# A change to a kernel

A Trainium2 kernel in raw Bass. Each change is traced through the code before it is run; then its result is given, and at the end why.

## The inputs

From the reference program:

~~~python
kernel_name = 'mk_lm_tower_d1_tok_ids2048_r4_e46c6d'
~~~

The reference program's inputs, by name, type and shape:

~~~text
x: int32 [16, 256]
L0_tok_emb_table: float32 [128, 512]
L0_tok_norm_weight: float32 [512]
L0_tok_proj_weight: float32 [512, 512]
L0_attn_Wq: float32 [512, 512]
L0_attn_Wk: float32 [512, 512]
L0_attn_Wv: float32 [512, 512]
L0_attn_Wo: float32 [512, 512]
L0_attn_gamma: float32 [32]
L0_attn_beta: float32 [32]
L0_ffn_SU_ug: float32 [512]
L0_ffn_SU_dp: float32 [2048]
L0_ffn_Wscale_ug: float32 [4096]
L0_ffn_Wscale_dp: float32 [512]
L0_ffn_W_up: float32 [2048, 512]
L0_ffn_W_gate: float32 [2048, 512]
L0_ffn_W_down: float32 [512, 2048]
~~~

## The kernel

This version passes the check below. Parts that the changes do not touch are left out, as marked.

~~~python
from contextlib import ExitStack
import concourse.bass as bass
from concourse import mybir
ALU = mybir.AluOpType
ACT = mybir.ActivationFunctionType
AX = mybir.AxisListType
F32 = mybir.dt.float32
F16 = mybir.dt.float16
I32 = mybir.dt.int32
U32 = mybir.dt.uint32
P = 128
SLOTS = 32
# ... lines 13 to 25 left out
DOWN_SQUARES = (4, 3, 3, 2, 2, 2)
# ... lines 27 to 30 left out
HADA_BESIDE = (11, 12, 13, 14, 15, 16, 16, 17, 17, 18, 18, 19, 19, 20, 21, 22)
DOWN_ORDER = (3, 2, 0, 1)
SUMS_AT = (4, 8, 12, 15)
ROWS_AT = (17, 19, 21, 23)
WO_AT = (18, 20, 22, 24)
X_LOW_AT = (20, 22, 24, 26)
X_MIX_AT = (23, 25, 27, 29)
FETCH_AT = {0: ((1, 0), (1, 1)), 1: ((1, 2), (1, 3)), 3: ((2, 0), (2, 1)), 4: ((2, 2), (2, 3)),
            7: ((3, 0), (3, 1)), 8: ((3, 2), (3, 3))}
NEXT_AT = (12, 14, 18, 25)
HEADS_AT0 = (4, 8, 12, 16)
O_AT0 = (5, 9, 13, 16)
O_FLIP_AT0 = (6, 10, 14, 17)
# ... lines 44 to 50 stand in the diff
B11, B21, B22, T1, T2, T3, T4 = range(7)
def units_before(s):
    return [UNIT_AT.index(s)] if s in UNIT_AT else []
def units_beside(s):
    return [TURNED + 2 * s, TURNED + 2 * s + 1] if s < UNITS_BESIDE else []
def down_squares(s):
    first = sum(DOWN_SQUARES[:s])
    return range(first, first + DOWN_SQUARES[s]) if s < len(DOWN_SQUARES) else ()
def down_splits(s):
    return [v for v in range(16) if SPLIT_BESIDE[v] == s]
def down_hadas(s):
    return [v for v in range(16) if HADA_BESIDE[v] == s]
def fetched(n, q, m):
    if q == 0:
        return 0, 4 * (n - 2) + m
    return 1 + m, 3 * (n - 2) + q - 1
def by_matmul(n):
    return isinstance(n, int) and n < 2
def later(n, slots):
# ... lines 70 to 75 stand in the diff
    return isinstance(n, int) and n == 0
def tower(nc, x, emb, norm_w, proj_w, wq, wk, wv, wo, gamma, beta, su_ug, su_dp, wsc_ug, wsc_dp,
          w_up, w_gate, w_down, c_square, c_half, c_column, out):
    VOCAB, D = emb.shape
    BATCH, SEQ = x.shape
    DH = gamma.shape[0]
    H = D // DH
    INTER = w_up.shape[0]
    DC = D // P
    FT = INTER // P
    T = 512
    NB = BATCH * SEQ // T
    QUADS = H // 4
# ... lines 89 to 92 left out
    assert VOCAB == P and SEQ == 256 and D == 512 and DH == 32 and FT == 16 and T == 2 * SEQ
# ... lines 94 to 101 left out
    with ctx:
# ... lines 103 to 107 left out
        att_tables = [nc.dram_tensor(f"att_table{q}", [VOCAB, 8 * P], F16, kind="Internal").ap() for q in range(QUADS)]
        products = nc.dram_tensor("products", [FT, P, 2 * 7 * 2 * P], F16, kind="Internal").ap()
        products_in = products.rearrange("f p (l c) -> p f l c", l=2)
# ... lines 111 to 113 left out
        val = sb("val", [P, 2, H, DH + 1], F16)
# ... lines 115 to 125 left out
        oT = sb("oT", [P, QUADS, 2, T], F16)
# ... lines 127 to 142 left out
        wide = sb("wide", [P, D])
# ... lines 144 to 180 left out
        nw_col, gamma_col, beta_col = cnt[:, 192:196], cnt[:, 196:197], cnt[0:DH, 197:198]
        prm, nw_rows = wide[0:52, 0:128], wide[64:68, 0:128]
# ... lines 183 to 185 left out
        beta_rows = late[0:DH, 0:512]
# ... lines 187 to 189 left out
        held = [wg[:, o:o + 3584].rearrange("p (l q k f) -> p l q k f", l=2, q=7, k=2) for o in HELD_AT]
# ... lines 191 to 211 left out
        banks = [ctx.enter_context(nc.psum_tensor(f"bank{i}", [P, 512], F32)) for i in range(8)]
# ... lines 213 to 216 left out
        HEADS = [banks[6 + i][:, 0:8 * (DH + 1)].rearrange("p (i d) -> p i d", d=DH + 1) for i in range(2)]
        WIDE_HEADS = [banks[4 + m][:, 0:8 * (DH + 1)].rearrange("p (j l d) -> p j l d", j=4, l=2) for m in range(4)]
# ... lines 219 to 230 left out
        ids_land idc_land hrow_land stored
# ... lines 232 to 236 left out
        gu_ss gu_rn gu_pow gu_scaled turned st_diag st_scaled st_hi st_lo st_low turn_land0 turn_land1 turn_land2
# ... lines 238 to 241 left out
        heads_ready den_done rden_done vl_copied o_summed o_done oh_done ol_done o_flipped oT_done
        wo_ready h1_done bn_done mv_done ve_done rstd_done xs_done xa_done xm_done xh_done xl_done
        flip_ready xc_done xhada_ready xThi_done xT_done
        direct_stored sums_stored chain_ready p3_ready seen corner_done xt_done
        gate_ready up_ready silu_done a_done ah_done al_done y_ready y_done y_last_done""".split()
        S = {n: sem(n) for n in names}
# ... lines 248 to 277 left out
        def p_pair(n, h):
            if by_matmul(n):
                return p16_odd if first(n) and h // 4 % 2 else p16
            return PB[h // 4 % 2]
        def feeding(b, f):
            return FT * b + (f - 2 * FT)
# ... lines 284 to 290 left out
        def staged_low(f):
            return UNITS - TURNED + f + 1
# ... lines 293 to 299 left out
        def _(sp):
# ... lines 301 to 307 left out
            def gu_load(n):
                w, g = (w_up if n % 2 else w_gate), n // 2
                rows_of_tile = w[512 * g:512 * g + 512, :].rearrange("(i p) d -> p i d", p=P)
                nc.sync.dma_start(raw[n], rows_of_tile).then_inc(S[f"gu_land{n}"], 16)
# ... lines 312 to 325 left out
            sp.wait_ge(S["qk_ready"], 1)
            down_load(0)
            sp.wait_ge(S["qk_ready"], 2)
            down_load(1)
            def load_ids_rows(n):
                sp.wait_ge(S["c_land"], 16)
                sp.wait_ge(S["onehotT_ready"], n)
                nc.sync.dma_start(ids_b[:, :], x_rows[n:n + 1, :].broadcast_to([P, T])).then_inc(S["ids_land"], 16)
            def store_tables():
                sp.wait_ge(S["a_lo"], 4)
                for q in range(QUADS):
                    nc.sync.dma_start(att_tables[q].rearrange("t (l h v) -> t l h v", l=2, v=P),
                                      att[:, :, 4 * q:4 * q + 4, :]).then_inc(S["tab_stored"], 16)
            def load_gather_ids(n):
                sp.wait_ge(S["c_land"], 16)
                nc.sync.dma_start(ids_p[:, :], x_cols[n, :, :]).then_inc(S["idp_land"], 16)
            def p_turn(n, q, m):
                way, g = fetched(n, q, m)
                sp.wait_ge(S[f"pg_land{way}"], 16 * g + 16)
                if n == 2 and q == 0 and m == 0:
                    sp.wait_ge(S["tab_stored"], 64)
                    sp.wait_ge(S["picked"], 2 * H)
                if n == 2 and q == 1 and m == 0:
                    sp.wait_ge(S["heads_ready"], 2 * QUADS)
                elif m == 0 and (n, q) != (2, 0):
                    sp.wait_ge(S["heads_ready"], QUADS * n + q - 1)
                nc.sync.dma_start_transpose(PB[q % 2][:, :, :, m * P:(m + 1) * P].rearrange("p l j t -> p (l j) t"),
                                            stages[way]).then_inc(S[f"pt_land{way}"], 16)
            def load_ids_columns(n):
                sp.wait_ge(S["c_land"], 16)
                sp.wait_ge(S["hrow_land"], 64 * n)
                nc.sync.dma_start(ids_c[:, :], x_cols[n, :, :]).then_inc(S["idc_land"], 16)
            def unit_turn(x):
                if x < UNITS:
                    sp.wait_ge(S["st_low"], x - TURNED + 1)
                else:
                    sp.wait_ge(S["st_lo"], x - UNITS + TURNED + 1)
                nc.sync.dma_start_transpose(unit_home(x), stage_of(x).rearrange("p l d -> p (l d)"))\
                    .then_inc(turning(x), 16)
            def o_turn(n, q):
                if q == 0:
                    sp.wait_ge(S["wo_ready"], 4 * n)
                sp.wait_ge(S["ol_done"], QUADS * n + q + 1)
                nc.sync.dma_start_transpose(oT[:, q, :, :].rearrange("p l (m t) -> p (l m) t", t=P),
                                            o16.rearrange("p l d -> p (l d)")).then_inc(S["oT_land"], 16)
            def x_turn(n, m):
                sp.wait_ge(S["xl_done"], 4 * n + m + 1)
                sp.wait_ge(S["xhada_ready"], 4 * n + m)
                nc.sync.dma_start_transpose(xn16.rearrange("p (k t) -> p k t", t=P),
                                            x16.rearrange("p l d -> p (l d)")).then_inc(S["xn_land"], 16)
            def store(b, m):
                sp.wait_ge(S["c_land"], 16)
                if m < 3:
                    sp.wait_ge(S["y_done"], 3 * b + m + 1)
# ... lines 380 to 385 stand in the diff
            def first_block():
                for s in range(SUMS_AT[3] + 1):
                    for x in units_beside(s) + [UNITS + v for v in down_splits(s)]:
                        unit_turn(x)
                    if s in (13, 15):
                        p_turn(2, 0, (s - 13) // 2)
                    if s - 1 in SUMS_AT:
                        o_turn(1, SUMS_AT.index(s - 1))
                last_unit_turns(16)
                o_turn(1, 3)
                last_unit_turns(17)
                p_turn(2, 0, 2)
                for m in range(4):
                    x_turn(1, m)
                p_turn(2, 0, 3)
                load_ids_columns(2)
                for m in range(4):
                    store(0, m)
            def block_io(b, n):
                for q in range(QUADS):
                    for m in range(4):
                        if q < 3:
                            p_turn(n, q + 1, m)
                        elif n < NB - 1 and m < 2:
# ... lines 410 to 416 stand in the diff
                for m in range(4):
# ... lines 418 to 426 stand in the diff
            load_gather_ids(2)
# ... lines 428 to 433 stand in the diff
            sp.wait_ge(S["h_stored"], 16)
        @block.gpsimd
        def _(pool):
            steps = [0]
            def link(ins):
                steps[0] += 1
                ins.then_inc(S["pool_step"], 1)
                pool.wait_ge(S["pool_step"], steps[0])
            link(nc.gpsimd.memset(mhalf[:, :], -0.5))
            link(nc.gpsimd.memset(centre, 0.0))
            for j in range(4):
                r = slice(DH * j, DH * j + DH)
                last = nc.gpsimd.memset(centre[r, DH * j:DH * j + DH], -1.0 / DH)
# ... lines 447 to 476 left out
            def unit_low(x):
                pool.wait_ge(S["st_hi"], x + 1)
                nc.gpsimd.tensor_tensor(stage_of(x)[:, 1, :], unit_raw(x), stage_of(x)[:, 0, :], ALU.subtract)\
                    .then_inc(S["st_low"], 1)
# ... lines 481 to 496 left out
                if not (n == 2 and (q == 1 or q == 0 and m == 0)):
                    pool.wait_ge(S[f"pt_land{way}"], 16 * g)
                nc.gpsimd.indirect_dma_start(stages[way], None, att_tables[q],
                                             bass.IndirectOffsetOnAxis(ids_p[:, m:m + 1].bitcast(U32), axis=0))\
                    .then_inc(S[f"pg_land{way}"], 16)
            def fetch(n, s):
                for q, m in FETCH_AT.get(s, ()) if n > 1 else ():
                    gather(n, q, m)
                if s in NEXT_AT and n < NB - 1:
                    gather(n + 1, 0, NEXT_AT.index(s))
            def head_low(n, q):
                pool.wait_ge(S["oh_done"], QUADS * n + q + 1)
# ... lines 509 to 515 stand in the diff
                    m = ROWS_AT.index(s)
                    pool.wait_ge(S["h_stored"], 16)
                    pool.wait_ge(S["oT_land"], 16 * QUADS * n)
                    pool.wait_ge(S["h1_done"], 4 * n + m)
                    nc.gpsimd.indirect_dma_start(h_row[:, :], None, h_table,
                                                 bass.IndirectOffsetOnAxis(ids_c[:, m:m + 1].bitcast(U32), axis=0))\
                        .then_inc(S["hrow_land"], 16)
                if s in wo_at:
                    m = wo_at.index(s)
                    pool.wait_ge(S["ve_done"], 4 * n + m + 1)
                    power(rstd[:, m:m + 1], ve[:, m:m + 1]).then_inc(S["rstd_done"], 1)
            def feed(b, s):
                if s < FT:
# ... lines 529 to 532 left out
            def prep_low(f):
                _, sums, halves_of = prep_home(f)
                pool.wait_ge(S["st_hi"], staged(f))
                nc.gpsimd.tensor_tensor(halves_of[:, 1, :], sums, halves_of[:, 0, :], ALU.subtract).then_inc(S["st_low"], 1)
# ... lines 537 to 539 left out
            for s in range(SLOTS0):
# ... lines 541 to 546 left out
                if s in FIRST_ROWS_AT:
                    first_row(FIRST_ROWS_AT.index(s))
# ... lines 549 to 560 left out
            for s in range(SLOTS):
                fetch(1, s)
                if s - 1 in SUMS_AT:
                    head_low(1, SUMS_AT.index(s - 1))
# ... lines 565 to 578 left out
            for b in range(2, NB - 1):
# ... lines 580 to 585 left out
            for s in range(1, SLOTS):
                feed(NB - 1, s - 1)
        @block.vector
        def _(dve):
# ... lines 590 to 685 left out
            def ids(n):
                if by_matmul(n):
# ... lines 688 to 698 left out
                if by_matmul(n):
                    dve.wait_ge(S["heads_ready"], QUADS * n)
                for c in range(4):
                    last = nc.vector.tensor_scalar((onehot0 if by_matmul(n) else onehot)[:, c, :], iota_row, ids_f[:, c:c + 1], None, ALU.is_equal)
# ... lines 703 to 707 left out
            nc.vector.memset(val[:, 0, :, DH:DH + 1], 1.0)
            nc.vector.memset(val[:, 1, :, DH:DH + 1], 0.0).then_inc(S["v_lo"], 1)
            dve.wait_ge(S["gb_land"], 32)
            dve.wait_ge(S["blk_set"], 1)
            blocks_of = gamma_all.rearrange("p (a j) -> p a j", j=DH)
            gamma_of = gb[:, 0:DH].rearrange("p (a j) -> p a j", a=1).broadcast_to([P, 4, DH])
            link(nc.vector.tensor_tensor(blocks_of, ident.rearrange("p (a j) -> p a j", j=DH), gamma_of, ALU.mult))
            link(nc.vector.reduce_sum(gamma_col, gamma_all, AX.X))
            link(nc.vector.tensor_tensor(gamma_all[0:DH, 0:DH], ident[0:DH, 0:DH], gb[0:DH, DH:2 * DH], ALU.mult))
            link(nc.vector.reduce_sum(beta_col, gamma_all[0:DH, 0:DH], AX.X))
            link(nc.vector.tensor_tensor(centre, centre, ident, ALU.add))
            nc.vector.tensor_scalar(gamma_centre, centre, gamma_col, None, ALU.mult).then_inc(S["gm_ready"], 1)
            nc.vector.tensor_scalar(beta_rows.rearrange("p (h j) -> p h j", j=DH),
                                    centre[0:DH, 0:DH].rearrange("p (a j) -> p a j", a=1).broadcast_to([DH, H, DH]),
# ... lines 722 to 747 left out
            def heads(v, n=H):
                return v.rearrange("p (h d) -> p h d", d=DH)
            def per_head(v):
                return v.rearrange("p (h a) -> p h a", a=1).broadcast_to([P, H, DH])
            def features(i):
# ... lines 753 to 755 left out
                nc.vector.tensor_scalar(var, var, 1.0 / DH, 1e-5, ALU.mult, ALU.add).then_inc(S["pow_asked"], 1)
# ... lines 757 to 776 left out
            def val_low():
                dve.wait_ge(S["v_hi"], 1)
                nc.vector.scalar_tensor_tensor(val[:, 1, :, 0:DH], heads(QKV[2][:, :]), V_TOP, val[:, 0, :, 0:DH],
# ... lines 780 to 799 left out
            def product(n, s):
                if s < H:
                    i = H * n + s
                    if by_matmul(n):
# ... lines 804 to 826 left out
            def wide_head_rows(n, q):
                i = QUADS * n + q
                dve.wait_ge(S["vl_copied"], i - 2 * QUADS + 1)
                for m in range(4):
                    z = WIDE_HEADS[m][:, :, 0, DH:DH + 1].rearrange("p h a -> p (h a)")
# ... lines 832 to 835 left out
                for m in range(4):
                    part = wide[:, 128 * m:128 * m + 128].rearrange("p (j d) -> p j d", d=DH)
                    last = nc.vector.tensor_tensor(part, WIDE_HEADS[m][:, :, 0, 0:DH], part, ALU.add)
                last.then_inc(S["o_summed"], 1)
                dve.wait_ge(S["rden_done"], i + 1)
                dve.wait_ge(S["o_summed"], i - 2 * QUADS + 1)
                rows_of_heads = wide[:, :].rearrange("p (i d) -> p i d", d=DH)
                nc.vector.tensor_tensor(rows_of_heads, rows_of_heads,
                                        zr[:, :, :].rearrange("p m (h a) -> p (m h) a", a=1).broadcast_to([P, 16, DH]),
                                        ALU.mult).then_inc(S["o_done"], 1)
            def head_rows(n, q):
                if not by_matmul(n):
                    wide_head_rows(n, q)
                    return
                i = QUADS * n + q
                dve.wait_ge(S["heads_ready"], i + 1)
                for k in range(2):
                    z = HEADS[k][:, :, DH:DH + 1].rearrange("p (m h) a -> p m (h a)", m=2)
                    last = nc.vector.tensor_tensor(zr[:, 2 * k:2 * k + 2, :], z,
                                                   eps_col.rearrange("p (m a) -> p m a", a=1).broadcast_to([P, 2, 4]),
                                                   ALU.add)
                last.then_inc(S["den_done"], 1)
                dve.wait_ge(S["den_done"], i + 1)
                nc.vector.reciprocal(zr[:, :, :], zr[:, :, :]).then_inc(S["rden_done"], 1)
                dve.wait_ge(S["rden_done"], i + 1)
                dve.wait_ge(S["ol_done"], i)
                for k in range(2):
                    last = nc.vector.tensor_tensor(
                        wide[:, 256 * k:256 * k + 256].rearrange("p (i d) -> p i d", d=DH), HEADS[k][:, :, 0:DH],
                        zr[:, 2 * k:2 * k + 2, :].rearrange("p m (h a) -> p (m h) a", a=1).broadcast_to([P, 8, DH]),
                        ALU.mult)
                last.then_inc(S["o_done"], 1)
            def x_low(n, m):
                dve.wait_ge(S["xh_done"], 4 * n + m + 1)
                nc.vector.scalar_tensor_tensor(x16[:, 1, :], wide[:, :], rstd[:, m:m + 1], x16[:, 0, :],
                                               ALU.mult, ALU.subtract).then_inc(S["xl_done"], 1)
# ... lines 872 to 899 left out
            def prep(f):
# ... lines 901 to 904 left out
                if f == 3:
                    dve.wait_ge(S["direct_stored"], 512)
                if f:
                    dve.wait_ge(S["st_scaled"], staged_low(f - 1))
# ... lines 909 to 914 left out
                if f:
                    dve.wait_ge(S["st_low"], staged_low(f - 1))
# ... lines 917 to 919 left out
                nc.vector.tensor_tensor(s4, a12, s2, ALU.subtract).then_inc(S["st_scaled"], 1)
            def diagonal(b, f):
                dve.wait_ge(S["chain_ready"], chain(b, f, 3))
                dve.wait_ge(S["seen"], chain(b, f, 3))
                nc.vector.tensor_tensor(corners[f % 2].rearrange("p (a c) -> p a c", a=4)[:, 0:4:3, :],
                                        seen13[f % 2].rearrange("p (a c) -> p a c", a=2),
                                        PAIR[f % 2][:, :].rearrange("p (a c) -> p a c", a=2), ALU.add).then_inc(S["corner_done"], 1)
            def upper(b, f):
                dve.wait_ge(S["p3_ready"], feeding(b, f) + 1)
                nc.vector.tensor_tensor(corners[f % 2][:, 256:512], seen2[f % 2], PAIR[f % 2][:, 256:512], ALU.add)\
                    .then_inc(S["corner_done"], 1)
            def gated(b, f):
                dve.wait_ge(S["silu_done"], FT * b + f + 1)
                dve.wait_ge(S["seen"], chain(b, f, 4))
                dve.wait_ge(S["corner_done"], 2 * FT * b + (2 * f - 4 * FT + 1))
# ... lines 935 to 937 left out
            def row_of(n, m):
                return h1[:, n % 2, m, :] if isinstance(n, int) else h1[:, bass.ds(n % 2, 1), m, :].rearrange("p a d -> p (a d)")
            def row_sum(n, m):
                i = 4 * n + m
                dve.wait_ge(S["wo_ready"], i + 1)
                dve.wait_ge(S["hrow_land"], 64 if first(n) else 16 * (i + 1))
                row = row_of(n, m)
                if isinstance(n, int) and n == 1 and m < RING:
                    dve.wait_ge(*landed(UNITS + 13 + m))
                if isinstance(n, int) and n == 1 and m == RING:
                    dve.wait_ge(S["bound_done"], 1)
                nc.vector.scalar_tensor_tensor(row, WOUT[m % 2][:, :], k_o, row if first(n) else h_row[:, :], ALU.mult, ALU.add)\
# ... lines 950 to 953 left out
            def row_norm(n, m):
                i = 4 * n + m
                row = row_of(n, m)
                dve.wait_ge(S["par_land"], PARAMS)
                dve.wait_ge(S["bn_done"], i + 1)
                nc.vector.bn_aggr(mv[:, :], bn[:, :]).then_inc(S["mv_done"], 1)
                dve.wait_ge(S["mv_done"], i + 1)
                nc.vector.tensor_scalar(ve[:, m:m + 1], mv[:, 1:2], 1e-5, None, ALU.add).then_inc(S["ve_done"], 1)
                dve.wait_ge(S["xl_done"], i)
                dve.wait_ge(S["ol_done"], QUADS * n + QUADS)
                nc.vector.scalar_tensor_tensor(wide[:, :], row, mv[:, 0:1], su_b[:, :], ALU.subtract, ALU.mult)\
                    .then_inc(S["xs_done"], 1)
                dve.wait_ge(S["xs_done"], i + 1)
                butterfly(halves(x_mid, P), halves(wide[:, :], P)).then_inc(S["xa_done"], 1)
# ... lines 968 to 975 stand in the diff
                if s in mix_at:
                    (xT_low if by_matmul(n) else x_low_corner)(n, mix_at.index(s))
                if s in wo_at:
                    row_sum(n, wo_at.index(s))
                    row_norm(n, wo_at.index(s))
            def attend_first(s):
                if s in O_AT0:
                    head_rows(0, O_AT0.index(s))
            def tail():
                for m in range(4):
                    row_sum(0, m)
                    if m:
# ... lines 988 to 1009 left out
            def finish(b, m):
                i = 4 * b + m
                dve.wait_ge(S["y_ready"], i + 1)
                if m:
                    dve.wait_ge(S["stored"], 16 * i)
# ... lines 1015 to 1020 left out
            for s in range(SLOTS0):
# ... lines 1022 to 1029 left out
                if s - 1 in WO_UNIT_AT:
                    wo_low(WO_UNIT_AT.index(s - 1))
# ... lines 1032 to 1050 left out
            for s in range(SLOTS):
# ... lines 1052 to 1057 left out
                if s - 1 in SUMS_AT:
                    head_rows(1, SUMS_AT.index(s - 1))
# ... lines 1060 to 1086 left out
                if s == 0:
                    ids(2)
                else:
                    product(2, s)
                feed(1, s, UP[s % 2])
                if s == 0:
                    product(2, s)
                if s in (20, 24, 28):
                    finish(1, (s - 20) // 4)
                attend(2, s)
                for f in preps(s):
                    prep(f)
            finish(1, 3)
# ... lines 1100 to 1111 stand in the diff
            with dve.Fori(2, NB - 1) as b:
                for s in range(SLOTS):
                    corner_slot(b, s, True)
                    if s == 0:
                        product(b + 1, s)
                    if s in (20, 24, 28):
                        finish(b, (s - 20) // 4)
                    attend(b + 1, s)
                finish(b, 3)
            for s in range(SLOTS):
                corner_slot(NB - 1, s, False)
            for m in range(4):
                finish(NB - 1, m)
        @block.scalar
        def _(act):
            squares = {}
            def square_sum(dst, src, name, unused=sg[:, :], **kw):
                if squares:
                    act.wait_ge(S[squares["last"]], squares[squares["last"]])
                squares[name] = squares.get(name, 0) + 1
# ... lines 1132 to 1134 left out
            def copy(dst, src, **kw):
                return nc.scalar.activation(dst, src, ACT.Copy, **kw)
            def gu_square(n, i):
                if i == 0:
                    act.wait_ge(S[f"gu_land{n}"], 16)
# ... lines 1140 to 1151 left out
            def unit_high(x):
                if x < TURNED:
                    n, i = unit_place(x)
                    act.wait_ge(S["turned"], x + 1)
                    copy(wgu[:, n, i, 0, :, :].rearrange("p k f -> p (k f)"), TURN[x % 3][:, :]).then_inc(S["st_hi"], 1)
# ... lines 1157 to 1161 left out
                if x < UNITS:
                    act.wait_ge(S["gu_scaled"], x // 8 + 1)
                    copy(unit_raw(x), unit_raw(x), scale=unit_scale(x)).then_inc(S["st_scaled"], 1)
                    act.wait_ge(S["st_scaled"], x - TURNED + 1)
                    copy(stage_of(x)[:, 0, :], unit_raw(x)).then_inc(S["st_hi"], 1)
                else:
                    act.wait_ge(S["d_mix"], 4 * min(x - UNITS, 3) + 4)
                    act.wait_ge(S["split_scaled"], 1)
                    copy(stage_of(x)[:, 0, :], unit_raw(x), scale=unit_scale(x)).then_inc(S["st_hi"], 1)
            nc.scalar.dma_start(nw_rows, in_rows(norm_w)).then_inc(S["nw_land"], 16)
            nc.scalar.dma_start(gb[:, 0:DH], rows(gamma, DH)).then_inc(S["gb_land"], 16)
            nc.scalar.dma_start(gb[:, DH:2 * DH], rows(beta, DH)).then_inc(S["gb_land"], 16)
# ... lines 1174 to 1178 left out
            def small_copy(u):
                act.wait_ge(S["t_ready"], u + 1)
                copy(small_t[u // 4][:, u % 4, :], TURN_SMALL[u][:, :]).then_inc(S["t_copied"], 1)
# ... lines 1182 to 1191 left out
            copy(xTf, VT[:, :]).then_inc(S["vt_copied"], 1)
# ... lines 1193 to 1205 left out
            def qk_copy(i):
                act.wait_ge(S["qk_turned"], i + 1)
                copy(qkT[:, 512 * i:512 * i + 512], QK_TURN[i][:, :]).then_inc(S["qk_copied"], 1)
# ... lines 1209 to 1217 left out
            copy(cnt[:, :], COUNT0[:, :]).then_inc(S["count_copied"], 1)
# ... lines 1219 to 1223 left out
            for j in range(4):
# ... lines 1225 to 1227 left out
                copy(att_v[:, 0, j, :, :], sq[:, j, :].rearrange("p (q v) -> p q v", v=P), scale=32.0).then_inc(S["a_hi"], 1)
            def val_high():
                act.wait_ge(S["v_ready"], 1)
                copy(val[:, 0, :, 0:DH], QKV[2][:, :].rearrange("p (h d) -> p h d", d=DH), scale=V_TOP).then_inc(S["v_hi"], 1)
            def wo_high(k):
                if k == 0:
                    act.wait_ge(S["wo_scale"], 4)
                act.wait_ge(S["t_ready"], 17 + k)
                copy(wo_t[:, 0, k, :], TURN[(TURNED + k) % 3][:, :], scale=vn[:, k:k + 1]).then_inc(S["wo_hi"], 1)
            def product(n, s):
                if s == 0 and not first(n):
                    act.wait_ge(S["count_ready"], n + 1)
                    act.wait_ge(S["p_done"], H * n)
                    copy(cnt[:, :], COUNT[:, :]).then_inc(S["count_copied"], 1)
                if s < H:
                    i = H * n + s
                    act.wait_ge(S["p_done"], i + 1)
                    if s % 4 == 0 and isinstance(n, int) and n == 1:
                        act.wait_ge(S["heads_ready"], QUADS * n + s // 4)
# ... lines 1247 to 1264 stand in the diff
            def xT_high(n, m):
                act.wait_ge(S["xhada_ready"], 4 * n + m + 1)
                if m == 0:
                    act.wait_ge(S["up_ready"], FT * n)
                copy(xT[:, 0, :, m * P:(m + 1) * P], PICK[1][:, :].rearrange("p (k t) -> p k t", t=P))\
                    .then_inc(S["xThi_done"], 1)
            def x_high_corner(n, m):
                i, c = 4 * n + m, slice((m % 2) * P, (m % 2) * P + P)
                mixed = PICK[1][:, :].rearrange("p (q k t) -> p q k t", q=2, k=2)
                act.wait_ge(S["xhada_ready"], i + 1)
                if m == 0 and isinstance(n, int):
                    act.wait_ge(S["up_ready"], FT * n)
                    act.wait_ge(S["sums_stored"], 160)
                elif m == 0:
                    act.wait_ge(S["p3_ready"], feeding(n, 0))
                if m < 2:
                    copy(x_corner[:, 0:2, 0, :, c], mixed)
                    copy(x_kept[m], PICK[1][:, :]).then_inc(S["xThi_done"], 1)
                    return
                copy(x_corner[:, B22, 0, :, c], mixed[:, 1, :, :]).then_inc(S["xThi_done"], 1)
                act.wait_ge(S["xt_done"], 6 * n + 3 * (m - 2) - 9)
                copy(x_sums[:, :, 0, :, c], x_t.rearrange("p (q k t) -> p q k t", q=4, k=2)).then_inc(S["xThi_done"], 1)
            def x_high(n, m):
                act.wait_ge(S["xm_done"], 4 * n + m + 1)
                act.wait_ge(S["rstd_done"], 4 * n + m + 1)
                if first(n):
                    act.wait_ge(S["flip_ready"], m)
                elif not (isinstance(n, int) and m == 0):
                    act.wait_ge(S["xn_land"], 16 * (4 * (n - 1) + m))
                copy(x16[:, 0, :], wide[:, :], scale=rstd[:, m:m + 1]).then_inc(S["xh_done"], 1)
            def attend(n, s):
# ... lines 1296 to 1303 stand in the diff
                if s in O_AT0:
                    head_high(0, O_AT0.index(s))
                if s in O_FLIP_AT0:
                    q = O_FLIP_AT0.index(s)
                    act.wait_ge(S["o_flipped"], q + 1)
                    copy(oT[:, q, :, :], banks[6][:, :].bitcast(F16).rearrange("p (l t) -> p l t", l=2))\
                        .then_inc(S["oT_done"], 1)
            def x_copied(m):
                act.wait_ge(S["flip_ready"], m + 1)
                act.wait_ge(S["xhada_ready"], m)
                copy(xn16, PICK[0][:, :].bitcast(F16)).then_inc(S["xc_done"], 1)
            def tail():
                for m in range(4):
# ... lines 1317 to 1325 left out
            def down_unit(v):
# ... lines 1327 to 1330 left out
                copy(wd[:, DOWN_ORDER[v % 4], v // 4, 0, :, :].rearrange("p f d -> p (f d)"), D_HADA[v][:, :],
# ... lines 1332 to 1336 left out
                    nc.scalar.activation(sg[:, :], bank[:, :], ACT.Silu, scale=sc[:, s:s + 1]).then_inc(S["silu_done"], 1)
            def direct_store(f):
                for up in range(2):
                    quarters_of = wgu[:, 2 * (f // 4) + up, f % 4, :, 2 * up:4, :].rearrange("p l k f -> p l (k f)")
                    home = products_in[:, f, :, 512:768] if up else products_in[:, f, :, 0:512]
                    nc.scalar.dma_start(home, quarters_of).then_inc(S["direct_stored"], 16)
            def prep_high(f):
                _, sums, halves_of = prep_home(f)
                act.wait_ge(S["st_scaled"], staged_low(f))
                if f:
                    act.wait_ge(S["sums_stored"], 16 * f)
                copy(halves_of[:, 0, :], sums).then_inc(S["st_hi"], 1)
# ... lines 1349 to 1380 stand in the diff
                    see(corners[s % 2][:, 512:768], b, s, 4)
            def corner_high(b, s):
                if 0 < s <= FT:
                    f = s - 1
                    if f == FT - 4 and not (isinstance(b, int) and b == NB - 1):
                        for way in range(1, 5):
                            act.wait_ge(S[f"pt_land{way}"], 48 * b)
                    act.wait_ge(S["a_done"], FT * b + f + 1)
                    copy(hid[:, 0, f, :], a_pair[f % 2]).then_inc(S["ah_done"], 1)
            def feed_high(b, s):
                if s < FT:
                    if s == FT - 4 and not (isinstance(b, int) and b in (0, NB - 1)):
# ... lines 1393 to 1395 left out
                    copy(hid[:, 0, s, :], a32[:, :]).then_inc(S["ah_done"], 1)
            for s in range(SLOTS0):
# ... lines 1398 to 1402 left out
                if s in WO_UNIT_AT:
                    wo_high(WO_UNIT_AT.index(s))
# ... lines 1405 to 1408 left out
                if s in WO_SQUARES_AT:
                    act.wait_ge(S["w_land3"], 16)
                    rt = WO_SQUARES_AT.index(s)
# ... lines 1412 to 1414 left out
            for s in range(SLOTS):
# ... lines 1416 to 1420 left out
                if s - 1 in SUMS_AT:
                    head_high(1, SUMS_AT.index(s - 1))
# ... lines 1423 to 1431 left out
            act.wait_ge(S["y_ready"], 4)
            act.wait_ge(S["stored"], 64)
            for s in range(SLOTS):
                if s:
                    product(2, s)
                feed(1, s, GATE[s % 2])
                feed_high(1, s)
                if s == 0:
                    product(2, s)
                attend(2, s)
                for f in range(4 * s, min(4 * s + 4, FT)):
                    direct_store(f)
                for f in preps(s - 2):
# ... lines 1445 to 1452 stand in the diff
                    product(b + 1, s)
                    corner_high(b, s)
                    attend(b + 1, s)
            for s in range(SLOTS):
                corner_slot(NB - 1, s, False)
                corner_high(NB - 1, s)
        @block.tensor
        def _(pe):
            mm = nc.tensor.matmul
            def turn(bank, pieces, rights, done):
                for i in range(4):
                    if rights is None:
# ... lines 1465 to 1468 left out
            def split_mm(dst, w, v, first, final, **kw):
                mm(dst, w[0], v[0], start=first, stop=False, **kw)
# ... lines 1471 to 1490 left out
            def down_hada(v):
                if v and (HADA_BESIDE[v] < FT or v % 2 == 0 and HADA_BESIDE[v - 2] < FT):
                    pe.wait_ge(S["d_lo"], v)
                elif v > 1:
# ... lines 1495 to 1519 left out
            def beta_part(i):
                mm(QKV[i][:, :], ones[0:DH, :], beta_rows, start=True, stop=False)
# ... lines 1522 to 1553 left out
            def count(n, bank):
                for i in range(2):
                    c = SEQ * i
                    tokens = onehot0 if by_matmul(n) else onehot
# ... lines 1558 to 1579 left out
            for j in range(4):
                r = slice(DH * j, DH * j + DH)
                for q in range(QUADS):
# ... lines 1583 to 1590 left out
            def picks(n, s):
                if s == 0 and not first(n):
# ... lines 1593 to 1595 left out
                for h in () if not by_matmul(n) else (0, 1) if s == 0 else (s + 1,) if s + 1 < H else ():
# ... lines 1597 to 1599 left out
                    if first(n) and h < 4:
                        pe.wait_ge(S["a_lo"], h + 1)
                    if h < 2 and not first(n):
# ... lines 1603 to 1607 left out
            def sums(n, s):
                heads_at, wo_at, mix_at = (HEADS_AT0, (), ()) if first(n) else (SUMS_AT, later(n, WO_AT), later(n, X_MIX_AT))
                if s in heads_at:
                    q = heads_at.index(s)
                    pe.wait_ge(S["pl_done"], H * n + 4 * q + 4)
                    if first(n):
                        pe.wait_ge(S["oT_done"], q)
                    if not (first(n) and q == 0):
                        pe.wait_ge(S["o_done"], QUADS * n + q)
                    if q == 0:
                        pe.wait_ge(S["count_copied"], n + 1)
                    if first(n) and q == 0:
# ... lines 1620 to 1622 left out
                    for m in range(4) if not by_matmul(n) else ():
                        for j in range(4):
                            both = val[:, :, 4 * q + j, :]
                            mm(WIDE_HEADS[m][:, j, :, :], weights[:, 0, j, m * P:(m + 1) * P], both, start=j == 0, stop=False,
                               skip_group_check=True)
                            last = mm(WIDE_HEADS[m][:, j, 0, :], weights[:, 1, j, m * P:(m + 1) * P], both[:, 0, :],
                                      start=False, stop=j == 3, skip_group_check=True)
                    for m in range(4) if by_matmul(n) else ():
# ... lines 1631 to 1636 left out
                    last.then_inc(S["heads_ready"], 1)
                if first(n) and s in O_FLIP_AT0:
                    q = O_FLIP_AT0.index(s)
                    pe.wait_ge(S["ol_done"], QUADS * n + q + 1)
# ... lines 1641 to 1646 left out
                if s in mix_at:
                    x_mix(n, mix_at.index(s))
                if s in wo_at:
                    wo_rows(n, wo_at.index(s))
# ... lines 1651 to 1653 left out
            def x_flip(m):
                pe.wait_ge(S["xl_done"], m + 1)
# ... lines 1656 to 1662 left out
            def x_mix(n, m):
                if first(n):
# ... lines 1665 to 1668 left out
                if first(n) and m == 0:
# ... lines 1670 to 1674 left out
            def wo_rows(n, m):
                if m == 0 and first(n):
                    pe.wait_ge(S["oT_done"], QUADS)
                    pe.wait_ge(S["wo_lo"], 4)
                elif m == 0:
                    pe.wait_ge(S["oT_land"], 16 * QUADS * n)
# ... lines 1681 to 1703 left out
            def quarter_product(dst, f, w, x, begin, final):
                for k in range(2):
                    last = split_mm(dst, [held[f % HELD][:, l, w, k, :] for l in range(2)], [XQ[x][:, l, k, :] for l in range(2)],
                                    begin and k == 0, final and k == 1, skip_group_check=not begin)
                return last
            def p1(b, f):
                j = feeding(b, f)
# ... lines 1711 to 1715 left out
                pe.wait_ge(S[f"gu_land{f % HELD}"], 16 * (uses(f % HELD) * (b - 2) + f // HELD + 2))
# ... lines 1717 to 1719 left out
            def p2(b, f):
                j = feeding(b, f)
# ... lines 1722 to 1725 left out
                if j >= 2:
                    pe.wait_ge(S["corner_done"], 2 * j - 2)
                quarter_product(PAIR[f % 2][:, 0:256], f, A12, B21, True, True)
            def corner_products(b, f):
                j = feeding(b, f)
# ... lines 1731 to 1745 left out
                pe.wait_ge(S["corner_done"], 2 * j + 1)
# ... lines 1747 to 1754 left out
            def feed_down(b, s):
                m, part = (s - FT) // 4, (s - FT) % 4
                if b >= 2 and part == 0:
                    pe.wait_ge(*((S["seen"], chain(b, FT - 2 + m, 4)) if m < 2 else (S["corner_done"], 2 * feeding(b, FT - 4 + m) + 2)))
# ... lines 1759 to 1774 left out
            def feed(b, s):
                if s < FT and b >= 2:
                    corner_products(b, s)
                elif s < FT:
# ... lines 1779 to 1792 left out
            for s in range(SLOTS0):
# ... lines 1794 to 1798 left out
                if s in WO_UNIT_AT:
                    wo_turn(WO_UNIT_AT.index(s))
# ... lines 1801 to 1804 left out
            for s in range(SLOTS):
                now = down_hadas(s)
                if s < FT:
# ... lines 1808 to 1819 left out
                    if s == FIT_BESIDE + 1:
                        pe.wait_ge(S["o_done"], QUADS + 1)
# ... lines 1822 to 1830 left out
                if s == SUMS_AT[0]:
                    pe.wait_ge(S["bound_low"], 2)
                if s == SUMS_AT[1]:
                    pe.wait_ge(S["bound_low"], 3)
                attend(1, s)
            for b in range(1, NB - 1):
# ... lines 1837 to 1839 left out
            for s in range(SLOTS):
                feed(NB - 1, s)
# ... lines 1842 to 1873 left out
~~~

## The check

Each version is built for the chip and then run in the instruction-level simulator with its race detector on. The run must end, and the outputs must be finite and agree with the reference within bounds. A version can fail by a data race, a semaphore race, a deadlock, NaN or inf, wrong values, a read of memory that it has not written, or a refusal by the build. The simulator fills memory that was never written with NaN and refuses most reads of bytes that still belong to an earlier tile. The race detector takes semaphore waits and drains, with what follows from them, as order. Queue order serves between TensorE's matmuls and transposes, except in the row-tile case below; on another engine it does not order a compute instruction's write after an earlier compute instruction's read, whatever the distance. It also counts as data races, when nothing orders them, two engines on one PSUM bank and 32-partition quadrant, reads included; two matmuls from different row tiles of one tiling mode into one bank and quadrant; and two Pool instructions in which different Q7 cores both read or both write the same 16 partitions, the cores being counted from each operand's start partition. A wait on an engine's compute instruction covers its earlier compute instructions. Most reads of SBUF or PSUM bytes last written under another tensor's name are refused, padding included.

## Change 1, to the kernel above

~~~diff
--- before.py
+++ after.py
@@ -44,7 +44,10 @@
 FIRST_ROWS_AT = (6, 8, 9, 11)
 SLOTS0 = 18
 PREP_AT = (0, 2, 4, 5, 7, 8, 10, 11, 13, 14, 16, 18, 20, 22, 24, 26)
-FIRST_LOADS_AT = {21: (0,), 23: (3,), 28: (4, 5), 30: (1, 2)}
+HEADS_SEEN_AT = (5, 9, 13, 16)
+HEADS_HIGH_AT = (6, 10, 14, 16)
+LOADS_BESIDE = ((6, 7, 8, 9), (10, 11, 12, 13), (14, 15), (4, 5, 0))
+LAST_LOADS = (1, 2, 3)
 HELD = 6
 HELD_AT = (18432, 11264, 14848, 22016, 25600, 29184)
 A11, A12, A22, S1, S2, S3, S4 = range(7)
@@ -70,6 +73,10 @@
     return slots if by_matmul(n) else tuple(s + 1 for s in slots)
 def preps(s):
     return [f for f in range(16) if PREP_AT[f] == s]
+def seen_at(n):
+    return SUMS_AT if isinstance(n, int) and n < 3 else HEADS_SEEN_AT
+def high_at(n):
+    return SUMS_AT if isinstance(n, int) and n < 3 else HEADS_HIGH_AT
 def uses(r):
     return 3 if r < 4 else 2
 def first(n):
@@ -380,6 +387,17 @@
                 else:
                     sp.wait_ge(S["y_last_done"], b + 1)
                 nc.sync.dma_start(out_rows[b, m, :, :], o_out[m][:, :]).then_inc(S["stored"], 16)
+            def first_load(r):
+                sp.wait_ge(S["direct_stored"], 512)
+                sp.wait_ge(S["st_scaled"], staged_low({0: 11, 3: 12}.get(r, 15)))
+                sp.wait_ge(S["sums_stored"], 256 if r in (1, 2) else 16 * r + 16)
+                if r in (1, 2):
+                    sp.wait_ge(S["st_low"], staged_low(15))
+                nc.sync.dma_start(held[r].rearrange("p l q k f -> p (l q k f)"), products[r, :, :]).then_inc(S[f"gu_land{r}"], 16)
+            def held_load(b, f):
+                r, left = f % HELD, f - HELD if f >= HELD else max(g for g in range(FT) if g % HELD == f)
+                sp.wait_ge(S["corner_done"], 2 * feeding(b, left) + 2)
+                nc.sync.dma_start(held[r].rearrange("p l q k f -> p (l q k f)"), products[f, :, :]).then_inc(S[f"gu_land{r}"], 16)
             def last_unit_turns(s):
                 for v in down_splits(s):
                     unit_turn(UNITS + v)
@@ -410,7 +428,16 @@
                             p_turn(n + 1, 0, m)
                     if q == 2 and n < NB - 1:
                         load_gather_ids(n + 1)
+                    if b > 1 and q == 0:
+                        for f in LOADS_BESIDE[0]:
+                            held_load(b, f)
                     o_turn(n, q)
+                    if b > 1 and q < 3:
+                        for f in LOADS_BESIDE[q + 1]:
+                            held_load(b, f)
+                if b > 1:
+                    for f in LAST_LOADS:
+                        held_load(b, f)
                 if n < NB - 1:
                     p_turn(n + 1, 0, 2)
                 x_turn(n, 0)
@@ -418,9 +445,17 @@
                     if m == 3 and n < NB - 1:
                         p_turn(n + 1, 0, 3)
                         load_ids_columns(n + 1)
+                    if b == 1 and m == 3:
+                        for r in (4, 5, 1, 2):
+                            first_load(r)
                     store(b, m)
+                    if b == 1 and m < 2:
+                        first_load((0, 3)[m])
                     if m < 3:
                         x_turn(n, m + 1)
+            def last_loads():
+                for f in range(HELD, FT):
+                    held_load(NB - 1, f)
             load_ids_rows(1)
             store_tables()
             load_ids_columns(1)
@@ -428,6 +463,7 @@
             first_block()
             for b in range(1, NB - 1):
                 block_io(b, b + 1)
+            last_loads()
             for m in range(4):
                 store(NB - 1, m)
             sp.wait_ge(S["stored"], 16 * 4 * NB)
@@ -509,7 +545,7 @@
                 nc.gpsimd.tensor_tensor(o16[:, 1, :], wide[:, :], o16[:, 0, :], ALU.subtract)\
                     .then_inc(S["ol_done"], 1)
             def attend(n, s):
-                sums_at, wo_at = (O_AT0, ()) if first(n) else (SUMS_AT, later(n, WO_AT))
+                sums_at, wo_at = (O_AT0, ()) if first(n) else (high_at(n), later(n, WO_AT))
                 if s in sums_at and n != 1:
                     head_low(n, sums_at.index(s))
                 if s in ROWS_AT and not first(n):
@@ -968,8 +1004,8 @@
                 dve.wait_ge(S["xa_done"], i + 1)
                 butterfly(halves(wide[:, :], 2 * P), halves(x_mid, 2 * P)).then_inc(S["xm_done"], 1)
             def attend(n, s):
-                if s in SUMS_AT and not by_matmul(n):
-                    head_rows(n, SUMS_AT.index(s))
+                if s in seen_at(n) and not by_matmul(n):
+                    head_rows(n, seen_at(n).index(s))
                 low_at, mix_at, wo_at = later(n, X_LOW_AT), later(n, X_MIX_AT), later(n, WO_AT)
                 if s in low_at:
                     x_low(n, low_at.index(s))
@@ -1100,12 +1136,15 @@
             def corner_slot(b, s, attending):
                 if 0 < s <= FT:
                     upper(b, s - 1)
+                corner_first = s in HEADS_HIGH_AT and s < FT
+                if corner_first:
+                    diagonal(b, s)
                 if attending:
                     if s == 0:
                         ids(b + 1)
                     else:
                         product(b + 1, s)
-                if s < FT:
+                if s < FT and not corner_first:
                     diagonal(b, s)
                 if 0 < s <= FT:
                     gated(b, s - 1)
@@ -1247,18 +1286,19 @@
                     if s % 4 == 0 and s >= 8 and first(n):
                         act.wait_ge(S["heads_ready"], s // 4 - 1)
                     copy(p_pair(n, s)[:, 0, s % 4, :], prod[:, s % 2, :]).then_inc(S["ph_done"], 1)
+            def head_seen(n, q):
+                act.wait_ge(S["heads_ready"], QUADS * n + q + 1)
+                act.wait_ge(S["ol_done"], QUADS * n + q)
+                if q == 0:
+                    act.wait_ge(S["xl_done"], 4 * n)
+                for m in range(4):
+                    last = copy(wide[:, 128 * m:128 * m + 128].rearrange("p (j d) -> p j d", d=DH),
+                                WIDE_HEADS[m][:, :, 1, 0:DH])
+                last.then_inc(S["vl_copied"], 1)
             def head_high(n, q):
-                if not by_matmul(n):
-                    act.wait_ge(S["heads_ready"], QUADS * n + q + 1)
-                    act.wait_ge(S["ol_done"], QUADS * n + q)
-                    if q == 0:
-                        act.wait_ge(S["xl_done"], 4 * n)
-                        act.wait_ge(S["stored"], 64 * n - 64)
-                    for m in range(4):
-                        last = copy(wide[:, 128 * m:128 * m + 128].rearrange("p (j d) -> p j d", d=DH),
-                                    WIDE_HEADS[m][:, :, 1, 0:DH])
-                    last.then_inc(S["vl_copied"], 1)
                 act.wait_ge(S["o_done"], QUADS * n + q + 1)
+                if not by_matmul(n) and q == 0:
+                    act.wait_ge(S["stored"], 64 * n - 64)
                 if not first(n) and not (isinstance(n, int) and q == 0):
                     act.wait_ge(S["oT_land"], 16 * (QUADS * (n - 1) + q))
                 copy(o16[:, 0, :], wide[:, :]).then_inc(S["oh_done"], 1)
@@ -1296,8 +1336,11 @@
                 wo_at, mix_at = later(n, WO_AT), later(n, X_MIX_AT)
                 if s - 1 in wo_at:
                     x_high(n, wo_at.index(s - 1))
-                if s in SUMS_AT and not by_matmul(n):
-                    head_high(n, SUMS_AT.index(s))
+                if not by_matmul(n):
+                    if s in SUMS_AT and high_at(n) is SUMS_AT:
+                        head_seen(n, SUMS_AT.index(s))
+                    if s in high_at(n):
+                        head_high(n, high_at(n).index(s))
                 if s in mix_at:
                     (xT_high if by_matmul(n) else x_high_corner)(n, mix_at.index(s))
             def attend_first(s):
@@ -1349,32 +1392,22 @@
             def prep_store(f):
                 act.wait_ge(S["st_low"], staged_low(f))
                 nc.scalar.dma_start(products_in[:, f, :, 768:1792], prep_home(f)[2]).then_inc(S["sums_stored"], 16)
-            def held_load(r, f):
-                nc.scalar.dma_start(held[r].rearrange("p l q k f -> p (l q k f)"), products[f, :, :]).then_inc(S[f"gu_land{r}"], 16)
-            def first_load(r):
-                if r == 0:
-                    act.wait_ge(S["direct_stored"], 512)
-                act.wait_ge(S["st_scaled"], staged_low({0: 11, 3: 12}.get(r, 15)))
-                if r == 1:
-                    act.wait_ge(S["sums_stored"], 256)
-                held_load(r, r)
             def see(dst, b, f, number):
                 act.wait_ge(S["chain_ready"], chain(b, f, number))
                 copy(dst, CHAIN[f % 2][:, 0:256]).then_inc(S["seen"], 1)
-            def corner_slot(b, s, loading):
+            def corner_slot(b, s, attending):
                 if s == 0:
                     see(seen13[0][:, 0:256], b, 0, 1)
                 if s < FT:
                     see(seen2[s % 2], b, s, 2)
+                if attending and s in HEADS_SEEN_AT:
+                    head_seen(b + 1, HEADS_SEEN_AT.index(s))
+                if s < FT:
                     see(seen13[s % 2][:, 256:512], b, s, 3)
                 if 0 < s <= FT:
                     f = s - 1
                     act.wait_ge(S["corner_done"], 2 * FT * b + (2 * f - 4 * FT + 2))
                     nc.scalar.activation(sg[:, :], corners[f % 2][:, 0:512], ACT.Silu, scale=sc[:, f:f + 1]).then_inc(S["silu_done"], 1)
-                    if f + HELD < FT:
-                        held_load(f % HELD, f + HELD)
-                    elif loading:
-                        held_load(f % HELD, f % HELD)
                 if s + 1 < FT:
                     see(seen13[(s + 1) % 2][:, 0:256], b, s + 1, 1)
                 if s < FT:
@@ -1445,8 +1478,6 @@
                     prep_store(f)
                 for f in preps(s - 1):
                     prep_high(f)
-                for r in FIRST_LOADS_AT.get(s, ()):
-                    first_load(r)
             with act.Fori(2, NB - 1) as b:
                 for s in range(SLOTS):
                     corner_slot(b, s, True)
~~~

### Trace

1. The hunks in order.
- Constants: `FIRST_LOADS_AT` goes; `HEADS_SEEN_AT`, `HEADS_HIGH_AT`, `LOADS_BESIDE`, `LAST_LOADS` come.
- `seen_at`, `high_at`: later slots for n ≥ 3 or a loop register.
- SP gains `first_load`, `held_load`: write `held[r]`, read `products`, increment `gu_land{r}`.
- `block_io`: `held_load` calls around `o_turn`, `first_load` calls around `store`; `last_loads`.
- Pool `attend`: `head_low` at `high_at(n)`.
- DVE `attend`: `head_rows` at `seen_at(n)`; `diagonal` before `product` at s = 6, 10, 14.
- ACT: `head_high` split; `head_seen` reads `WIDE_HEADS` (banks 4 to 7), writes `wide`; the `stored` wait moves behind the `wide` copies.
- ACT's `held_load`, `first_load` and their calls go; `head_seen` enters `corner_slot`.

2. Load counts. Tile f sits in slot f % 6. `HELD_AT` steps of 3584 equal 2·7·2·128, the row of `products`. Per block SP loads 6..9, 10..13, 14, 15, then 4, 5, 0, then 1, 2, 3. Slots 0 to 3 get three loads, slots 4 and 5 two, matching `uses`. PE waits `16 * (uses(f % HELD) * (b - 2) + f // HELD + 2)`: b=2, f=0 needs 32 (one `gu_load` plus `first_load`); f=6 needs 48; b=3, f=0 needs 80, reached after loads 6, 12, 0. The last block gets only 6..15 from `last_loads`, as with `loading` False before. The counts are unchanged.

3. Overwrite of a held slot. `left` for f=6 is 0; for f=4, 10; f=5, 11; f=0, 12; f=3, 15. The wait is `corner_done >= 2 * feeding(b, left) + 2 = 2·FT·b + 2·left − 4·FT + 2`, the same value as ACT's wait before its old load. `corner_done` rises once in `diagonal(f)`, once in `upper(f)`, strictly alternating; `corner_first` only moves `diagonal` ahead of `product`, still after `upper(b, s - 1)`. Does `upper(left)` cover every PE read? It waits `p3_ready`, while product 4 of the chain is seen after the Silu (`see(corners[s % 2][:, 512:768], b, s, 4)`). In the old ACT order, `see(..., f, 4)` at slot f preceded the load at slot f+1, so ACT also held `chain_ready >= chain(b, f, 4)`. SP has no such wait. PE's `corner_products` waits `corner_done >= 2 * j + 1` late in its body, after `diagonal`, and `upper` adds `PAIR[:, 256:512]`, so p3 follows that wait. Whether product 4 is issued before p3 lies in lines 1731 to 1754, left out.

4. Semaphore steps on `gu_land{r}`. Load f+6 into slot r is issued only after `upper(f)`, which follows PE's wait on the landing of f. One DMA per semaphore is in flight, which keeps to the Trainium skill, "DMA: Bandwidth & Descriptors": two transfers in flight on one semaphore can meet a wait early.

5. `first_load` and `sums_stored`. New wait: `sp.wait_ge(S["sums_stored"], 256 if r in (1, 2) else 16 * r + 16)`: 16 for r=0, 64 for r=3, 80 for r=4, 96 for r=5. These are intermediate values of a semaphore that 16 `prep_store` DMAs share. Can two be in flight? `prep_high(f)` waits `sums_stored >= 16 * f` before writing the halves; `prep_store(f)` waits `st_low` for f, which Pool raises after `st_hi` of f. So store f is issued after store f−1 has fully landed: value 16(r+1) means stores 0..r exactly. The wait is unambiguous, and the DRAM columns 768:1792 of row r are ordered. Columns 0:768 are covered by `direct_stored >= 512` (16 tiles × 2 × 16).

6. Old contents of `held[r]`, views of `wg`. The old loads sat at ACT slots 21, 23, 28, 30 of block 1 and inherited ACT's waits: all `silu_done` work of block 1, so PE's reads of the gate weights. SP must get this otherwise. r=0 follows `store(1, 0)`, which waits `y_done >= 4`; `finish(1, 0)` waits `y_ready >= 5`, a PE increment of the down stage, after all gate and up matmuls of block 1. That covers PE. DVE's prep reads are covered by `st_scaled` at `staged_low(11)`, `(12)`, `(15)`, as before; that wait through DVE's `st_low` wait at `staged_low(f - 1)` covers earlier Pool work. For r=1, 2 the wait for 256 and `st_low` of 15 covers the staging. r=4, 5 previously came at slot 28 with `prep_high(15)` at slot 27 passed, so `sums_stored >= 240`; now only 80 and 96 plus `st_scaled` of 15, which implies `st_low` of 14 and `st_hi` of 14, hence `sums_stored >= 224`. Which `prep_home` areas overlap which slot is left out.

7. Cycles through SP. Block b=2, n=3, q=0: SP issues `p_turn(3, 1, m)`, then waits `upper(5..)`: precisely `upper(0..3)`, slots 1 to 4, before `o_turn(3, 0)`. q=0 afterwards waits `upper(4..7)`, slots 5 to 8. `o_turn(3, 0)` needs `ol_done` from slot 6, while PE at slot 6 needs load 6, issued already. Loads 10..13 follow by about slot 8, needed from slot 9 on. But `p_turn(3, 2, m)` comes after `upper(7)` at DVE slot 8; does DVE before `upper(b, 7)` need that turn? `product(3, 8)` at slot 8 comes after `upper`, and products up to 7 use quad 1. Closed. `p_turn(3, 2, 0)` waits `heads_ready >= 13`, PE slot 4, fine. Loads 14, 15 follow `o_turn(3, 1)` (slot 10), wait `upper(8)`, `upper(9)`; then `p_turn(3, 3, m)` is needed by product 12. `o_turn(3, 2)` at slot 14 is followed by waits on `upper(10..12)`, already passed. `o_turn(3, 3)` needs slot 16; `upper(15)` is slot 16's first DVE instruction. No cycle shows.

8. ACT and DVE order. Slot 5: ACT `head_seen` waits `heads_ready` (PE slot 4) and `ol_done` of the previous quad; DVE `head_rows` in slot 5's `attend` waits `vl_copied`; ACT `head_high` at slot 6 waits `o_done`. Slot 9's `head_seen` waits `ol_done >= 4n+1`, Pool slot 6. Slot 16: `head_seen` precedes `head_high` on ACT. PE at slot 8 waits `o_done >= 4n+1` from DVE slot 5. Banks 4 to 7: ACT reads, then DVE after `vl_copied`, then PE after `o_done`; order kept. For n=2, `head_seen` then `head_high` at `SUMS_AT` is the old sequence.

9. The moved `stored` wait. It now precedes only the write of `o16`, not of `wide`. `wide` is its own tensor; `store` reads `o_out`, whose home is left out. Writes to `wide` in `row_norm` never waited on `stored` of the block in hand, so `wide` is not the store source; the wait stays ahead of `o16`.

10. Weighing. Counts, semaphore steps and cycles close. The riskiest access is SP's `held_load` writing `held[r]` with only `sp.wait_ge(S["corner_done"], 2 * feeding(b, left) + 2)`; it closes when p3 is the last reader, and the printed `feed_down` uses the same `corner_done` value as its end-of-tile mark for tiles 14 and 15, though `seen` at product 4 for others. The printed lines show no certain fault; a data race there or in `first_load` is the likeliest failure. The forecast is a pass.

Verdict before the run: it passes the check (chance of passing: 60 in 100).

### Result

The version deadlocked.

~~~text
DeadlockException: Deadlock detected!
simulate(): machine quiescent with 5 timeline(s) still parked — deadlock:
  Core 0: SP waits for PL, PL waits for SP.
  The program has branches, so an instruction said to be still to come may never run.
  Core 0: SP is stuck at I-361 (DmaTransposeAnt, kernel.py:376): ol_done (Sem221) is 14 and must be >= 15. PL I-1503 (TensorTensor, kernel.py:545) would add 1, but comes 4 instructions after I-1496, where PL is stuck; 17 more instructions would add to it.
  Core 0: PL is stuck at I-1496 (RegisterMove, just before kernel.py:535): pt_land0 (Sem200) is 128 and must be >= 144. SP I-370 (DmaTransposeAnt, kernel.py:359) would add 16, but comes 5 instructions after I-361, where SP is stuck; 15 more instructions would add to it.
  Core 0: ACT is stuck at I-6191 (EventSemaphore, just before kernel.py:1175): heads_ready (Sem214) is 15 and must be >= 16. PE I-9876 (Matmult, kernel.py:1659) would add 1, but comes 32 instructions after I-9844, where PE is stuck; 16 more instructions would add to it.
  Core 0: PE is stuck at I-9844 (EventSemaphore, just before kernel.py:1657): pl_done (Sem213) is 62 and must be >= 64. PL I-1499 (TensorTensor, kernel.py:521) would add 1, but comes 2 instructions after I-1496, where PL is stuck; 65 more instructions would add to it.
  Core 0: DVE is stuck at I-4299 (RegisterAlu, just before kernel.py:972): silu_done (Sem249) is 47 and must be >= 48. ACT I-5722 (Activation, kernel.py:1410) adds 1 on each pass of its loop, and ACT is stuck in that loop at I-6191; 31 more instructions would add to it.
~~~

## Trying a fix

SP at `o_turn(3, 2)` needs `ol_done` 15, which Pool's `head_low(3, 2)` adds. Pool waits in `gather(4, 0, 1)` for `pt_land0` 144: `fetched` gives 4·2 + 1 = 9, times 16. The missing step is `p_turn(4, 0, 0)`, which `block_io` issues for q = 3, behind `o_turn(3, 2)`. `NEXT_AT` puts the gather in slot 14. `HEADS_HIGH_AT` moved `head_low(3, 2)` from slot 12 to that slot, and the message places it behind the gather. PE waits for `pl_done` from the same Pool stream, ACT for PE's `heads_ready` 16, and DVE for ACT's `silu_done` 48. The gather must follow that `head_low`: slot 15 does so without disturbing SP's order. The gathers at 12, 18 and 25 and those of `FETCH_AT` wait for no turn behind a later `head_low`.

~~~diff
--- before.py
+++ after.py
@@ -39,4 +39,5 @@
             7: ((3, 0), (3, 1)), 8: ((3, 2), (3, 3))}
 NEXT_AT = (12, 14, 18, 25)
+NEXT_LATE_AT = (12, 15, 18, 25)
 HEADS_AT0 = (4, 8, 12, 16)
 O_AT0 = (5, 9, 13, 16)
@@ -76,4 +77,6 @@
 def seen_at(n):
     return SUMS_AT if isinstance(n, int) and n < 3 else HEADS_SEEN_AT
+def next_at(n):
+    return NEXT_AT if isinstance(n, int) and n < 3 else NEXT_LATE_AT
 def high_at(n):
     return SUMS_AT if isinstance(n, int) and n < 3 else HEADS_HIGH_AT
@@ -539,6 +542,6 @@
                 for q, m in FETCH_AT.get(s, ()) if n > 1 else ():
                     gather(n, q, m)
-                if s in NEXT_AT and n < NB - 1:
-                    gather(n + 1, 0, NEXT_AT.index(s))
+                if s in next_at(n) and n < NB - 1:
+                    gather(n + 1, 0, next_at(n).index(s))
             def head_low(n, q):
                 pool.wait_ge(S["oh_done"], QUADS * n + q + 1)
~~~

Pool now raises `ol_done` to 15 in slot 14, so SP can pass `o_turn(3, 2)`, the loads of 4, 5 and 0 (DVE slots 11 to 13) and `p_turn(4, 0, 0)` before the gather needs it. `p_turn(4, 0, 1)` follows in time for `o_turn(3, 3)` at slot 16. Gather order and counts stay, and n below 3 is untouched. What may still show is a race or deadlock in slots 16 to 31 or a later block. Chance of passing: 72 in 100.

The patched version passed the check.

The pass confirms the cycle and its cure: from n = 3 on, the gather for m = 1 stands in slot 15, behind `head_low` of slot 14, and slots 16 to 31 and later blocks end too; the patched version was not run on a chip. The patch gives up only that gather's slot 14. "The gather must follow that `head_low`" is too strong: `p_turn(4, 0, 0)` waits for `pg_land0` 144 and `heads_ready` 15, neither of which needs it, so issuing that turn before `o_turn(3, 2)` would also break the cycle.

## Why change 1 failed

Each engine passes its waits in program order; this comes from the code. A wait may therefore not stand ahead of an increment that another queue needs before it can satisfy that wait. Before the change `head_low` of q = 2 stood in slot 12 and the gather for m = 1 in slot 14, so SP could pass `o_turn(n, 2)` and issue `p_turn(n + 1, 0, 0)` in between. For n = 2 both `seen_at` and `high_at` still give `SUMS_AT`, which is why the fault begins at n = 3. A chip would hang too (not run), since the waits cannot be met on any schedule.

The trace in hindsight. Step 7 went wrong. It took `o_turn(3, 2)` as passing at slot 14 and concluded "No cycle shows", which is false. It tested SP only against DVE and PE, and assumed that Pool reaches `head_low` at slot 14 unhindered. No step visited Pool's `fetch`. The printed code showed the clash: 14 stands in both `NEXT_AT` and `HEADS_HIGH_AT`, Pool's printed loop for n = 1 calls `fetch(1, s)` ahead of `head_low` (the body of the loop over `b` is left out; the message shows the same order there), the gather waits `16 * g` on `pt_land{way}`, and `elif n < NB - 1 and m < 2` puts the matching turn after `o_turn(n, 2)`.

The races suspected in steps 3, 6 and 10 involve `held_load` and `first_load`, which the patched version keeps; the race detector raised nothing there. Step 10 repeated the error of step 7 in saying that the cycles close. It was also wrong that `seen` serves other tiles in `feed_down`: `seen` serves m < 2 (tiles 14, 15), while `corner_done` serves `FT - 4 + m` for m = 2, 3, also tiles 14 and 15.

To carry over. When a change moves a producer to a later slot on one engine, list every wait that now precedes it on that engine and check that none needs an instruction another queue issues only after waiting, directly or through further queues, for that producer.
